# A change to a kernel

A Trainium2 kernel in raw Bass. Each change is traced through the code before it is run; then its result is given, and at the end why.

## The inputs

From the reference program:

~~~python
kernel_name = 'mk_adj_ffn_d1_adj_r2_6f88b2'
~~~

The reference program's inputs, by name, type and shape:

~~~text
x: float32 [8, 1024, 128]
adj: float32 [1024, 1024]
L0_gnn_W1: float32 [256, 128]
L0_gnn_b1: float32 [256]
L0_gnn_g1: float32 [256]
L0_gnn_be1: float32 [256]
L0_gnn_W2: float32 [128, 256]
L0_gnn_b2: float32 [128]
L0_gnn_g2: float32 [128]
L0_gnn_be2: float32 [128]
L0_ffn_Wr: float32 [128, 8]
L0_ffn_W1s: float32 [128, 512]
L0_ffn_b1s: float32 [512]
L0_ffn_W2s: float32 [512, 128]
L0_ffn_b2s: float32 [128]
L0_ffn_W1p: float32 [8, 128, 512]
L0_ffn_b1p: float32 [8, 512]
L0_ffn_W2p: float32 [8, 512, 128]
L0_ffn_b2p: float32 [8, 128]
~~~

## The kernel

This version passes the check below. Parts that the changes do not touch are left out, as marked.

~~~python
import concourse.bass as bass
from concourse import mybir
from contextlib import ExitStack
P = 128
D = 128
NODES = 1024
BATCH = 8
TOK = BATCH * NODES
CH = NODES // P
BLK = TOK // P
H = 256
HG = H // P
F = 512
FC = F // P
E = 8
T = 512
NT = TOK // T
BT = T // P
HALVES = 2
HB = BLK // HALVES
HT = NT // HALVES
TR = 256
RB = TR // P
GB = 8
GH = HB // GB
TILES = (2 * TOK // HALVES + E * (TR - 1)) // TR
NR = HALVES * TILES
STEP = 2
XGROUPS = ((0, 2), (2, 4), (4, BATCH))
LATE = 34
SUM0 = 23
ROW = D + 2
SKIP = 1 << 20
WSCALE = 256.0
EPS = 1e-5
BIG = 3.0e38
VEC = dict(b1=(0, HG), g1=(2, HG), be1=(4, HG), b2=(6, 1), g2=(7, 1), be2=(8, 1), b1s=(9, FC), b1p=(13, E * FC))
NVEC = 13 + E * FC
def build(nc, x, adj, W1, b1, g1, be1, W2, b2, g2, be2, Wr, W1s, b1s, W2s, b2s, W1p, b1p, W2p, b2p, out):
    f32, f16, i32 = mybir.dt.float32, mybir.dt.float16, mybir.dt.int32
    ALU = mybir.AluOpType
    ACT = mybir.ActivationFunctionType
    AX = mybir.AxisListType
    ds = bass.ds
    def wait_alone(engine, semaphore, value, tick):
        engine.wait_ge(semaphore, value)
        engine.sem_inc(tick, 1)
    class Experts:
        def __init__(self, engine, table):
            self.engine, self.table = engine, table
            self.regs = [engine.alloc_register(f"expert{n}") for n in range(3)]
            self.later = [engine.alloc_register(f"later{n}") for n in range(2)]
        def fetch_first(self):
            for n in range(3):
                self.engine.reg_load(self.regs[n], self.table[0:1, n:n + 1])
        def fetch(self, g):
            self.engine.load(self.later, self.table[0:1, ds(g, 2)])
        def shift(self):
            self.engine.reg_mov(self.regs[0], self.regs[2])
            for n in range(2):
                self.engine.reg_mov(self.regs[n + 1], self.later[n])
        def of(self, n):
            return self.engine.snap(self.regs[n], min_val=0, max_val=E - 1)
    ctx = ExitStack()
    with ctx:
        def sb(name, cols, dt=f32, parts=P):
            return ctx.enter_context(nc.sbuf_tensor(name, [parts, cols], dt))
        def sem(name):
            return ctx.enter_context(nc.semaphore(name))
        xres = sb("xres", BLK * D)
        region1 = sb("region1", 16384)
        region2 = sb("region2", 16384)
        misc = sb("misc", HB * ROW)
        wprep = sb("wprep", 4096)
        r1h = region1[:, :].bitcast(f16)
        at_hi, at_lo = r1h[:, 0:8192], r1h[:, 8192:16384]
        xn_hi, xn_lo = r1h[:, 16384:24576], r1h[:, 24576:32768]
        wall = r1h[:, 0:(E + 1) * 2048]
        pay0 = region1[:, 9216:9216 + HB * ROW]
        ybuf = [region1[:, 13440 + 512 * u:13952 + 512 * u] for u in range(2)]
        b2p_raw = region1[0:2, 13440:13440 + E * D]
        b2p_hi = region1[0:2, 14464:14464 + E * D // 2].bitcast(f16)
        b2p_cut = region1[0:2, 15488:15488 + E * D // 2].bitcast(f16)
        adjn = region2[:, 0:8192]
        hpre = region2
        out2 = region2[:, 0:8192]
        r2h = region2[:, 8192:16384].bitcast(f16)
        xt_hi, xt_lo = r2h[:, 0:8192], r2h[:, 8192:16384]
        h32 = region2[:, 0:FC * T]
        fh = region2[:, 2048:6144].bitcast(f16)
        h_hi = [fh[:, 4096 * u:4096 * u + 2048] for u in range(2)]
        h_lo = [fh[:, 4096 * u + 2048:4096 * u + 4096] for u in range(2)]
        xr = [region2[:, 6144 + 320 * u:6144 + 320 * u + RB * ROW] for u in range(2)]
        yr = [region2[:, 6784 + 256 * u:7040 + 256 * u] for u in range(2)]
        xrh = region2[:, 7296:7808].bitcast(f16)
        xr_hi = [xrh[:, 512 * u:512 * u + 256] for u in range(2)]
        xr_lo = [xrh[:, 512 * u + 256:512 * u + 512] for u in range(2)]
        rdest = [region2[:, 7824 + 8 * u:7824 + 8 * u + RB].bitcast(i32) for u in range(2)]
        xnf = misc[:, 0:1024]
        aggf = [misc[:, 1024 + 512 * u:1536 + 512 * u] for u in range(2)]
        mh = misc[:, 2048:3072].bitcast(f16)
        agg_hi = [mh[:, 1024 * u:1024 * u + 512] for u in range(2)]
        agg_lo = [mh[:, 1024 * u + 512:1024 * u + 1024] for u in range(2)]
        dinvrow = misc[:, 3072:4096]
        diagd = misc[:, 1024:2048]
        junk = misc[:, 0:1024]
        junkd = misc[:, 2048:2176]
        hr = [misc[:, 1024 * u:1024 * u + 1024] for u in range(2)]
        mc = misc[:, 2048:4096].bitcast(f16)
        hr_hi = [mc[:, 2048 * u:2048 * u + 1024] for u in range(2)]
        hr_lo = [mc[:, 2048 * u + 1024:2048 * u + 2048] for u in range(2)]
        pay1 = misc[:, 0:HB * ROW]
        pay = [pay0, pay1]
        yload = [[misc[:, (2 * u + k) * 1024:(2 * u + k + 1) * 1024] for k in range(2)] for u in range(2)]
        wraw = [wprep[:, 1024 * u:1024 * u + 1024] for u in range(2)]
        wph = wprep[:, 2048:4096].bitcast(f16)
        wcut = [wph[:, 2048 * u:2048 * u + 2048] for u in range(2)]
        rt = [wprep[:, 256 * n:256 * n + 256] for n in range(16)]
        ident = sb("ident_sb", P)
        onesf = sb("onesf", P)
        ones16 = sb("ones16", P, f16)
        before16 = sb("before16", P, f16)
        gw1 = sb("gw1", HG * D)
        gw2 = sb("gw2", H)
        w1t_hi, w1t_lo = sb("w1t_hi", H, f16), sb("w1t_lo", H, f16)
        w2t_hi, w2t_lo = sb("w2t_hi", H, f16), sb("w2t_lo", H, f16)
        vrows = sb("vrows", P)
        vec = sb("vec", NVEC)
        wr_sb = sb("wr_sb", E)
        wr_hi, wr_lo = sb("wr_hi", E, f16), sb("wr_lo", E, f16)
        b2s_raw = sb("b2s_raw", D, parts=2)
        b2s_cut, b2s_hi = (gw1[0:2, n * D // 2:(n + 1) * D // 2].bitcast(f16) for n in range(2))
        st = sb("st", BLK * 6)
        st_bn = sb("st_bn", HG * NT * 6)
        msum, rstd = sb("msum", BLK), sb("rstd", BLK)
        mean = sb("mean", BLK)
        ids = sb("ids", BLK, i32)
        tails = sb("tails", NR * RB * 2)
        second = [sb(f"second{s}", HB * 2) for s in range(HALVES)]
        sdiff, sm2 = sb("sdiff", BLK), sb("sm2", BLK)
        mhalf = sb("mhalf", BLK)
        csum = sb("csum", CH)
        rsum, diag, dinv = sb("rsum", CH), sb("diag", CH), sb("dinv", CH)
        bnm = sb("bnm", 2 * HG)
        bna, bnc = sb("bna", 4), sb("bnc", 4)
        bnv = sb("bnv", 4)
        desc8 = sb("desc8", E)
        tile_at = sb("tile_at", TILES)
        ones_hb = sb("ones_hb", HB)
        trash = sb("trash", RB * ROW)
        idx = [sb(f"idx{k}", BLK, i32) for k in range(2)]
        tile_f = sb("tile_f", TILES)
        tile_e = sb("tile_e", NR + 1, i32)
        small = [sb(f"small{n}", E) for n in range(4)]
        small_i = sb("small_i", E, i32)
        bank = [ctx.enter_context(nc.psum_tensor(f"bank{n}", [P, 512], f32)) for n in range(8)]
        wsc = nc.dram_tensor("weights_cut", (E + 1, P, 2048), f16, kind="Internal").ap()
        xs = nc.dram_tensor("rows_by_expert", (NR * TR, ROW), f32, kind="Internal").ap()
        ys = nc.dram_tensor("rows_by_token", (2 * TOK, D), f32, kind="Internal").ap()
        small_loaded = sem("small_loaded")
        late_loaded, b2p_loaded = sem("late_loaded"), sem("b2p_loaded")
        adj_loaded = [sem(f"adj_loaded{c}") for c in range(CH)]
        x_loaded = [sem(f"x_loaded{b}") for b in range(BATCH)]
        pool_made = sem("pool_made")
        pool_pow = sem("pool_pow")
        act_tick, pool_tick = sem("act_tick"), sem("pool_tick")
        pow_in = sem("pow_in")
        dve = sem("dve")
        act_s = sem("act_s")
        w_raw = [sem(f"w_raw{u}") for u in range(2)]
        w_cut = sem("w_cut")
        w_chain = sem("w_chain")
        w_kept = [sem(f"w_kept{u}") for u in range(2)]
        wall_loaded = sem("wall_loaded")
        trash_stored = sem("trash_stored")
        prep_t = sem("prep_t")
        prep_hi = sem("prep_hi")
        prep_ready = sem("prep_ready")
        adj_eye = sem("adj_eye")
        at_t, at_hi_done, at_lo_done = sem("at_t"), sem("at_hi_done"), sem("at_lo_done")
        colsum_done = sem("colsum_done")
        rowsum_done = sem("rowsum_done")
        diagd_done = sem("diagd_done")
        dinv_in_psum = sem("dinv_in_psum")
        xn_f, xn_h, xn_l = sem("xn_f"), sem("xn_h"), sem("xn_l")
        agg_done, agg_f, agg_h, agg_l = sem("agg_done"), sem("agg_f"), sem("agg_h"), sem("agg_l")
        up1_done, up1_out = sem("up1_done"), sem("up1_out")
        bn_ready, scale_in, wr_cut = sem("bn_ready"), sem("scale_in"), sem("wr_cut")
        c_relu, c_hi, c_lo, c_mm, c_out, c_stat = (sem(n) for n in ("c_relu", "c_hi", "c_lo", "c_mm", "c_out", "c_stat"))
        y_done, y_t, x2_done = sem("y_done"), sem("y_t"), sem("x2_done")
        row_done, row_t, xt_h, xt_l, lg_done, lg_out = (
            sem(n) for n in ("row_done", "row_t", "xt_h", "xt_l", "lg_done", "lg_out"))
        exp_in, exp_done = sem("exp_in"), sem("exp_done")
        oh_ready, rank_done, route_ready = sem("oh_ready"), sem("rank_done"), sem("route_ready")
        dispatched = [sem(f"dispatched{s}") for s in range(HALVES)]
        stats_done, ranks_out = sem("stats_done"), sem("ranks_out")
        tails_read, hi_r, bias_cut = sem("tails_read"), sem("hi_r"), sem("bias_cut")
        second_in, y_out, dest_in = sem("second_in"), sem("y_out"), sem("dest_in")
        up_done, gelu_done, lo_done, down_done, ffn_out = (
            sem(n) for n in ("up_done", "gelu_done", "lo_done", "down_done", "ffn_out"))
        xr_loaded = [sem(f"xr_loaded{u}") for u in range(2)]
        xr_t, xr_h, xr_l = sem("xr_t"), sem("xr_h"), sem("xr_l")
        returned = [sem(f"returned{u}") for u in range(2)]
        y_loaded = [sem(f"y_loaded{u}") for u in range(2)]
        y_used = sem("y_used")
        combined = sem("combined")
        stored = sem("stored")
        RING = 2
        block = ctx.enter_context(nc.Block())
        W1S, W1L, W2S, W2L = 0, 512, 1024, 1536
        NSH = NT * FC
        @block.sync
        def _(sp):
            def rows(v, n, at):
                sp.dma_start(vrows[at:at + n, :], v).then_inc(small_loaded, 16)
            rows(b1.rearrange("(g p) -> g p", p=P), HG, VEC["b1"][0])
            rows(g1.rearrange("(g p) -> g p", p=P), HG, VEC["g1"][0])
            rows(be1.rearrange("(g p) -> g p", p=P), HG, VEC["be1"][0])
            rows(b2.rearrange("(g p) -> g p", p=P), 1, VEC["b2"][0])
            rows(g2.rearrange("(g p) -> g p", p=P), 1, VEC["g2"][0])
            rows(be2.rearrange("(g p) -> g p", p=P), 1, VEC["be2"][0])
            rows(b1s.rearrange("(g p) -> g p", p=P), FC, VEC["b1s"][0])
            rows(b1p.rearrange("e (g p) -> (e g) p", p=P), E * FC, VEC["b1p"][0])
            sp.dma_start(gw1[:, :].rearrange("p (g d) -> p g d", g=HG),
                         W1.rearrange("(g p) d -> p g d", p=P)).then_inc(small_loaded, 16)
            sp.dma_start(gw2[:, :], W2).then_inc(small_loaded, 16)
            def raw(u, w1, w2):
                sp.dma_start(wraw[u][:, 0:F], w1).then_inc(w_raw[u], 16)
                sp.dma_start(wraw[u][:, F:2 * F].rearrange("p (c d) -> p c d", c=FC), w2).then_inc(w_raw[u], 16)
            def keep(u, e):
                sp.dma_start(wsc[ds(e, 1), :, :].rearrange("o p n -> (o p) n"), wcut[u]).then_inc(w_kept[u], 16)
            for c in range(CH):
                sp.dma_start(adjn[:, c * NODES:(c + 1) * NODES], adj[c * P:(c + 1) * P, :]).then_inc(adj_loaded[c], 16)
                if c == 1:
                    raw(0, W1s, W2s.rearrange("(c p) d -> p c d", p=P))
            for b in range(BATCH):
                sp.dma_start(xres[:, b * NODES:(b + 1) * NODES].rearrange("p (c d) -> p c d", c=CH),
                             x[b].rearrange("(c p) d -> p c d", p=P)).then_inc(x_loaded[b], 16)
            sp.dma_start(wr_sb[:, :], Wr).then_inc(late_loaded, 16)
            sp.dma_start(b2s_raw[:, :], b2s.rearrange("(o d) -> o d", o=1).broadcast_to((2, D))).then_inc(late_loaded, 16)
            sp.wait_ge(w_cut, 1)
            keep(0, E)
            with sp.Fori(0, E // 2) as i:
                for u in range(2):
                    raw(u, W1p[ds(2 * i + u, 1), :, :].rearrange("o p f -> (o p) f"),
                        W2p[ds(2 * i + u, 1), :, :].rearrange("o (c p) d -> p (o c) d", p=P))
                for u in range(2):
                    sp.wait_ge(w_cut, 2 * i + u + 2)
                    keep(u, 2 * i + u)
            sp.wait_ge(pool_made, 8)
            with sp.Fori(0, NR) as k:
                sp.dma_start(xs[ds(k * TR, TR), :].rearrange("(j p) n -> p j n", p=P),
                             trash[:, :].rearrange("p (j n) -> p j n", j=RB)).then_inc(trash_stored, 16)
            sp.wait_ge(agg_done, NT)
            sp.wait_ge(w_kept[0], 16 * (1 + E // 2))
            sp.wait_ge(w_kept[1], 16 * (E // 2))
            sp.dma_start(wall.rearrange("p (e n) -> p e n", e=E + 1), wsc.rearrange("e p n -> p e n")).then_inc(wall_loaded, 16)
            def load_rows(u, g, use):
                sp.wait_ge(xr_t, use)
                sp.wait_ge(tails_read, use)
                sp.dma_start(xr[u].rearrange("p (j n) -> p j n", j=RB),
                             xs[ds(g * TR, TR), :].rearrange("(j p) n -> p j n", p=P)).then_inc(xr_loaded[u], 16)
            sp.wait_ge(x2_done, NT + RING)
            sp.dma_start(b2p_raw, b2p.rearrange("(o e) d -> o (e d)", o=1).broadcast_to((2, E * D))).then_inc(b2p_loaded, 16)
            sp.wait_ge(dispatched[0], 16 * 2 * HB)
            for g in range(2):
                sp.dma_start(xr[g].rearrange("p (j n) -> p j n", j=RB),
                             xs[g * TR:(g + 1) * TR, :].rearrange("(j p) n -> p j n", p=P)).then_inc(xr_loaded[g], 16)
            with sp.Fori(1, TILES // 2) as i:
                for u in range(2):
                    load_rows(u, 2 * i + u, 2 * i + u - 1)
            load_rows(0, TILES - 1, TILES - 2)
            sp.wait_ge(dispatched[1], 16 * 2 * HB)
            load_rows(1, TILES, TILES - 1)
            def load_y(u, n):
                for k in range(2):
                    sp.dma_start(yload[u][k].rearrange("p (b d) -> p b d", b=GB),
                                 ys[ds(k * TOK + n * GB * P, GB * P), :].rearrange("(b p) d -> p b d", p=P)).then_inc(y_loaded[u], 16)
            def store(n):
                sp.dma_start(out[ds(n * GB * P, GB * P), :].rearrange("(b p) d -> p b d", p=P),
                             xres[:, ds(n * GB * D, GB * D)].rearrange("p (b d) -> p b d", b=GB)).then_inc(stored, 16)
            def load_pairs(first, end):
                with sp.Fori(first, end) as i:
                    for u in range(2):
                        load_rows(u, 2 * i + u, 2 * i + u - 1)
            def sum_step(w, n):
                load_y(w, n)
                load_pairs(SUM0 + 1 + n * STEP, SUM0 + 1 + (n + 1) * STEP)
            def store_earlier(n):
                sp.wait_ge(combined, n)
                store(n - 1)
            load_pairs((TILES + 1) // 2, SUM0 + 1)
            sp.wait_ge(returned[0], 16 * RB * (TILES + 1) // 2)
            sp.wait_ge(returned[1], 16 * RB * (TILES // 2))
            sum_step(0, 0)
            sum_step(1, 1)
            store_earlier(1)
            with sp.Fori(1, GH // 2) as m:
                for w in range(2):
                    sum_step(w, 2 * m + w)
                    store_earlier(2 * m + w)
            load_pairs(SUM0 + 1 + GH * STEP, NR // 2)
            store_earlier(GH)
            sp.wait_ge(returned[0], 16 * RB * NR // 2)
            sp.wait_ge(returned[1], 16 * RB * NR // 2)
            load_y(0, GH)
            load_y(1, GH + 1)
            with sp.Fori(GH // 2, GH - 1) as i:
                for u in range(2):
                    sp.wait_ge(combined, 2 * i + u + 1)
                    load_y(u, 2 * i + u + 2)
                    store(2 * i + u)
            for n in range(2 * GH - 2, 2 * GH):
                sp.wait_ge(combined, n + 1)
                store(n)
            sp.wait_ge(stored, 16 * (BLK // GB))
            sp.wait_ge(trash_stored, 16 * NR)
        @block.gpsimd
        def _(pool):
            pool.memset(ident[:, :], 0.0).then_inc(pool_made, 1)
            pool.memset(before16[:, :], 1.0).then_inc(pool_made, 1)
            pool.wait_ge(pool_made, 2)
            pool.affine_select(out=ident[:, :], in_=ident[:, :], compare_op=ALU.not_equal, fill=1.0,
                               base=0, pattern=[[-1, P]], channel_multiplier=1).then_inc(pool_made, 1)
            pool.affine_select(out=before16[:, :], in_=before16[:, :], compare_op=ALU.is_gt, fill=0.0,
                               base=0, pattern=[[1, P]], channel_multiplier=-1).then_inc(pool_made, 1)
            pool.memset(onesf[:, :], 1.0)
            pool.memset(ones16[:, :], 1.0)
            pool.memset(ones_hb[:, :], 1.0)
            pool.memset(mhalf[:, :], -0.5).then_inc(pool_made, 1)
            pool.iota(desc8[:, :], [[-1, E]], base=E, channel_multiplier=0, allow_small_or_imprecise_dtypes=True)
            pool.iota(tile_at[:, :], [[TR, TILES]], base=0, channel_multiplier=0,
                      allow_small_or_imprecise_dtypes=True).then_inc(pool_made, 1)
            pool.memset(tile_e[:, NR:NR + 1], 0)
            pool.memset(trash[:, :], 0.0).then_inc(pool_made, 1)
            pool.wait_ge(pool_made, 7)
            tv = trash[:, :].rearrange("p (j n) -> p j n", j=RB)
            pool.iota(tv[:, :, D:D + 1].bitcast(i32), [[P, RB], [0, 1]], base=SKIP, channel_multiplier=1).then_inc(pool_made, 1)
            def inverse_root(o, v, n, turn):
                pool.wait_ge(pow_in, turn)
                pool.tensor_tensor(o, v, mhalf[:, 0:n], ALU.pow).then_inc(pool_pow, 1)
            pool.iota(ids[:, :], [[P, BLK]], base=0, channel_multiplier=1).then_inc(pool_made, 1)
            def cut(u, turn, kept):
                v = wraw[u].rearrange("p (w f) -> p w f", w=2)
                parts = wcut[u].rearrange("p (w s f) -> p w s f", w=2, s=2)
                wait_alone(pool, w_raw[u], 32 * turn, pool_tick)
                pool.tensor_scalar(v, v, WSCALE, None, ALU.mult).then_inc(w_chain, 1)
                if kept is not None:
                    pool.wait_ge(w_kept[u], kept)
                return v, parts
            def cut2(u, v, parts, c):
                wait_alone(pool, w_chain, c + 1, pool_tick)
                pool.tensor_copy(parts[:, :, 0, :], v).then_inc(w_chain, 1)
                pool.wait_ge(w_chain, c + 2)
                pool.tensor_tensor(parts[:, :, 1, :], v, parts[:, :, 0, :], ALU.subtract).then_inc(w_cut, 1)
            v, parts = cut(0, 1, None)
            cut2(0, v, parts, 0)
            def batch_root(b, turn):
                inverse_root(rstd[:, b * CH:(b + 1) * CH], sm2[:, b * CH:(b + 1) * CH], CH, turn)
            batch_root(0, 1)
            inverse_root(dinv[:, :], diag[:, :], CH, 2)
            batch_root(1, 1)
            for n, (b0, b1) in enumerate(XGROUPS[1:]):
                for b in range(b0, b1):
                    batch_root(b, 3 + n)
            v, parts = cut(0, 2, 16)
            cut2(0, v, parts, 2)
            v, parts = cut(1, 1, None)
            cut2(1, v, parts, 4)
            with pool.Fori(1, E // 2) as i:
                for u in range(2):
                    v, parts = cut(u, i + (2 if u == 0 else 1), 16 * i + (16 if u == 0 else 0))
                    cut2(u, v, parts, 4 * i + 2 * u + 2)
            inverse_root(bna[:, 0:HG], bnv[:, 0:HG], HG, 5)
            inverse_root(bna[:, HG:HG + 1], bnv[:, HG:HG + 1], 1, 6)
            for s in range(HALVES):
                inverse_root(rstd[:, s * HB:(s + 1) * HB], sm2[:, s * HB:(s + 1) * HB], HB, 7 + s)
            pool.wait_ge(trash_stored, 16 * NR)
            def dispatch(s, k, n):
                blk = s * HB + n
                pool.indirect_dma_start(xs, bass.IndirectOffsetOnAxis(idx[k][:, blk:blk + 1], 0),
                                        pay[s][:, n * ROW:(n + 1) * ROW], None).then_inc(dispatched[s], 16)
            def second_tails(s):
                pool.wait_ge(dispatched[s], 16 * HB)
                pv = pay[s].rearrange("p (b n) -> p b n", n=ROW)
                pool.tensor_copy(pv[:, :, D:ROW], second[s][:, :].rearrange("p (b n) -> p b n", n=2)).then_inc(second_in, 1)
                pool.wait_ge(second_in, s + 1)
            def give_back(u, g):
                wait_alone(pool, y_out, g + 1 + RING, pool_tick)
                wait_alone(pool, dest_in, g + 1, pool_tick)
                for j in range(RB):
                    pool.indirect_dma_start(ys, bass.IndirectOffsetOnAxis(rdest[u][:, j:j + 1], 0),
                                            yr[u][:, j * D:(j + 1) * D], None,
                                            bounds_check=2 * TOK - 1, oob_is_err=False).then_inc(returned[u], 16)
            pool.wait_ge(route_ready, 1)
            for n in range(HB):
                dispatch(0, 0, n)
            second_tails(0)
            for n in range(HB):
                dispatch(0, 1, n)
            pool.wait_ge(route_ready, 2)
            for n in range(2 * HB - LATE):
                dispatch(1, 0, n)
            for g in range(LATE):
                give_back(g % 2, g)
                n = 2 * HB - LATE + g
                if n == HB:
                    second_tails(1)
                dispatch(1, n // HB, n % HB)
            with pool.Fori(LATE // 2, NR // 2) as i:
                for u in range(2):
                    give_back(u, 2 * i + u)
        @block.scalar
        def _(act):
            act.sem_inc(c_out, RING)
            act.sem_inc(gelu_done, FC)
# ... lines 417 to 433 left out
            def xn_high(b):
                wait_alone(act, xn_f, b + 1, act_tick)
                nc.scalar.activation(xn_hi[:, ds(b * NODES, NODES)], xnf, ACT.Copy).then_inc(xn_h, 1)
            def agg_high(u, t):
                act.wait_ge(agg_f, t + 1)
                nc.scalar.activation(agg_hi[u], aggf[u], ACT.Copy).then_inc(agg_h, 1)
            def hidden_out(u, t):
                for g in range(HG):
                    wait_alone(act, up1_done, 2 * t + g + 1, act_tick)
                    nc.scalar.activation(hpre[:, ds(g * TOK + t * T, T)], bank[2 + 2 * u + g][:, :], ACT.Identity,
                                         bias=vec[:, g:g + 1], scale=1.0 / WSCALE).then_inc(up1_out, 1)
# ... lines 445 to 450 left out
            def aggregated(b):
                agg_high(1, 2 * b + 1)
                hidden_out(0, 2 * b)
                agg_high(0, 2 * b + 2)
                hidden_out(1, 2 * b + 1)
            aggregated(0)
            with act.Fori(1, BATCH - 1) as b:
                xn_high(b + 1)
                aggregated(b)
# ... lines 460 to 463 left out
            def relu(u, t):
                wait_alone(act, c_lo, t + 1, act_tick)
                for g in range(HG):
                    nc.scalar.activation(hr[u][:, g * T:(g + 1) * T], hpre[:, ds(g * TOK + t * T, T)], ACT.Relu,
                                         bias=bnc[:, g:g + 1], scale=bna[:, g:g + 1]).then_inc(c_relu, 1)
            def second_out(u, t):
                wait_alone(act, c_mm, t + 1 + RING, act_tick)
                nc.scalar.activation(out2[:, ds(t * T, T)], bank[u][:, :], ACT.Identity,
                                     bias=vec[:, 6:7], scale=1.0 / WSCALE).then_inc(c_out, 1)
            relu(0, 0)
            relu(1, 1)
            with act.Fori(0, NT // 2 - 1) as i:
                for u in range(2):
                    relu(u, 2 * i + u + 2)
# ... lines 478 to 480 left out
            act.wait_ge(bn_ready, 2)
            with act.Fori(0, NT // 4) as q:
                for k in range(4):
                    wait_alone(act, y_t, 4 * q + k + 1, act_tick)
                    nc.scalar.activation(ybuf[k % 2], out2[:, ds((4 * q + k) * T, T)], ACT.Identity,
                                         bias=bnc[:, HG:HG + 1], scale=bna[:, HG:HG + 1]).then_inc(y_done, 1)
            def rows_high(b_, t):
                wait_alone(act, row_t, t + 1, act_tick)
                nc.scalar.activation(xt_hi[:, ds(t * T, T)], b_[:, :], ACT.Copy).then_inc(xt_h, 1)
            def exponentials(s):
                act.wait_ge(exp_in, s + 1)
                nc.scalar.activation(rt[3], rt[2], ACT.Exp).then_inc(exp_done, 1)
            with act.Fori(0, HT // 2) as i:
                for u in range(2):
                    rows_high(bank[2 + u], 2 * i + u)
            exponentials(0)
            def gelu_shared(u, t, c):
                act.wait_ge(up_done, FC * t + c + 1)
                act.wait_ge(lo_done, FC * t + c + 1)
                nc.scalar.activation(h32[:, c * T:(c + 1) * T], bank[c][:, :], ACT.Gelu,
                                     bias=vec[:, VEC["b1s"][0] + c:VEC["b1s"][0] + c + 1], scale=1.0 / WSCALE)
                nc.scalar.activation(h_hi[u][:, c * T:(c + 1) * T], bank[c][:, :], ACT.Gelu,
                                     bias=vec[:, VEC["b1s"][0] + c:VEC["b1s"][0] + c + 1],
                                     scale=1.0 / WSCALE).then_inc(gelu_done, 1)
            def gelus_shared(u, t):
                act.wait_ge(down_done, t + 1)
                for c in range(FC):
                    gelu_shared(u, t, c)
            gelus_shared(0, 0)
            with act.Fori(0, HT // 2) as i:
                for u in range(2):
                    rows_high(bank[6], HT + 2 * i + u)
                    gelus_shared(1 - u, 2 * i + u + 1)
            gelus_shared(1, HT + 1)
            exponentials(1)
            with act.Fori(HT // 2 + 1, NT // 2) as i:
                for u in range(2):
                    gelus_shared(u, 2 * i + u)
            def row_high(u, g):
                act.wait_ge(xr_t, g + 1)
                nc.scalar.activation(xr_hi[u], bank[6 + u][:, 0:TR], ACT.Copy).then_inc(xr_h, 1)
            experts = Experts(act, tile_e)
            def gelu_routed(g, number, chunks=range(FC)):
                e = experts.of(number)
                for c in chunks:
                    act.wait_ge(up_done, NSH + FC * g + c + 1)
                    wait_alone(act, lo_done, NSH + FC * g + c + 1, act_tick)
                    nc.scalar.activation(h32[:, c * TR:(c + 1) * TR], bank[c][:, 0:TR], ACT.Gelu,
                                         bias=vec[:, ds(e * FC + VEC["b1p"][0] + c, 1)],
                                         scale=1.0 / WSCALE).then_inc(gelu_done, 1)
            def weighted_out(u, g, free):
                if free is not None:
                    wait_alone(act, returned[u], free, act_tick)
                wait_alone(act, down_done, NT + g + 1 + RING, act_tick)
                for j in range(RB):
                    ins = nc.scalar.activation(yr[u][:, j * D:(j + 1) * D], bank[4 + u][:, j * D:(j + 1) * D], ACT.Copy,
                                               scale=tails[:, ds(g * RB * 2 + 2 * j + 1, 1)])
                ins.then_inc(y_out, 1)
# ... lines 539 to 559 left out
            act_pair(1)
            with act.Fori(2, NR // 2 - 1) as i:
                act_pair(i)
            last = NR // 2 - 1
# ... lines 564 to 568 left out
        def _(v):
            count = [0]
            def link(ins, base=None):
                count[0] += 1
                ins.then_inc(dve, 1)
                v.wait_ge(dve, count[0] if base is None else base + count[0])
# ... lines 575 to 581 left out
            def at_low(c):
                lov = at_lo.rearrange("p (m n) -> p m n", m=CH)
                hiv = at_hi.rearrange("p (m n) -> p m n", m=CH)
                for h in range(2):
                    v.wait_ge(at_hi_done, 2 * c + h + 1)
                    tt(lov[:, 4 * h:4 * h + 4, c * P:(c + 1) * P],
                       bank[2 * (c % 2) + h][:, :].rearrange("p (m n) -> p m n", m=4),
                       hiv[:, 4 * h:4 * h + 4, c * P:(c + 1) * P], ALU.subtract).then_inc(at_lo_done, 1)
            def variance(b0, n, base=None):
                sv = st[:, :].rearrange("p (b s) -> p b s", s=6)[:, b0:b0 + n, :]
                w = slice(b0, b0 + n)
                tt(msum[:, w], sv[:, :, 1], sv[:, :, 4], ALU.add)
                tt(sm2[:, w], sv[:, :, 2], sv[:, :, 5], ALU.add)
                link(tt(sdiff[:, w], sv[:, :, 1], sv[:, :, 4], ALU.subtract), base)
                ts(mean[:, w], msum[:, w], 0.5, None, ALU.mult)
                link(stt(sdiff[:, w], sdiff[:, w], D / 4.0, sdiff[:, w], ALU.mult, ALU.mult), base)
                link(tt(sm2[:, w], sm2[:, w], sdiff[:, w], ALU.add), base)
                ts(sm2[:, w], sm2[:, w], 1.0 / D, EPS, ALU.mult, ALU.add).then_inc(pow_in, 1)
            def norm_stats(b):
                v.wait_ge(x_loaded[b], 16)
                for n in range(b * CH, (b + 1) * CH):
                    ins = nc.vector.bn_stats(st[:, 6 * n:6 * n + 6], xres[:, n * D:(n + 1) * D])
                return ins
# ... lines 605 to 626 left out
            def group_stats(n):
                b0, b1 = XGROUPS[n]
                for b in range(b0, b1):
                    ins = norm_stats(b)
                link(ins)
                variance(b0 * CH, (b1 - b0) * CH)
# ... lines 633 to 642 left out
            def normalised_low(b):
                v.wait_ge(xn_h, b + 1)
                tt(xn_lo[:, ds(b * NODES, NODES)], xnf, xn_hi[:, ds(b * NODES, NODES)], ALU.subtract).then_inc(xn_l, 1)
            def agg_low(u, t, wait_free):
                v.wait_ge(agg_done, t + 1)
                if wait_free:
                    v.wait_ge(up1_done, 2 * t - 2)
                tt(aggf[u], bank[u][:, :], dinvrow[:, u * T:(u + 1) * T], ALU.mult).then_inc(agg_f, 1)
                v.wait_ge(agg_h, t + 1)
                tt(agg_lo[u], aggf[u], agg_hi[u], ALU.subtract).then_inc(agg_l, 1)
            def hidden_stats(t):
                v.wait_ge(up1_out, 2 * t + 2)
                for g in range(HG):
                    ins = nc.vector.bn_stats(st_bn[:, ds((g * NT + t) * 6, 6)], hpre[:, ds(g * TOK + t * T, T)])
                return ins
# ... lines 658 to 670 left out
            agg_low(0, 2, True)
            with v.Fori(1, BATCH - 1) as b:
                normalise(b + 1)
                hidden_stats(2 * b - 1)
# ... lines 675 to 689 left out
            def c_low(u, t):
                v.wait_ge(c_relu, 2 * t + 2)
                v.wait_ge(c_mm, t + 1)
                nc.vector.tensor_copy(hr_hi[u], hr[u]).then_inc(c_hi, 1)
                v.wait_ge(c_hi, t + 1)
                tt(hr_lo[u], hr[u], hr_hi[u], ALU.subtract).then_inc(c_lo, 1)
            def c_stats(t):
                v.wait_ge(c_out, t + 1 + RING)
                return nc.vector.bn_stats(st_bn[:, ds(t * 6, 6)], out2[:, ds(t * T, T)])
            c_low(0, 0)
            c_low(1, 1)
            with v.Fori(0, NT // 2 - 1) as i:
                for u in range(2):
                    c_low(u, 2 * i + u + 2)
# ... lines 704 to 712 left out
            def add_x(u, t):
                v.wait_ge(y_t, t + 1 + RING)
                tile = xres[:, ds(t * T, T)]
                tt(tile, tile, bank[u][:, :], ALU.add).then_inc(x2_done, 1)
            def x2_stats(t):
                v.wait_ge(x2_done, t + 1 + RING)
                for j in range(BT):
                    ins = nc.vector.bn_stats(st[:, ds((t * BT + j) * 6, 6)], xres[:, ds(t * T + j * D, D)])
                ins.then_inc(stats_done, 1)
# ... lines 722 to 724 left out
            def cut_bias(raw, hi, parts):
                link(ts(raw, raw, -WSCALE, None, ALU.mult))
                link(nc.vector.tensor_copy(hi, raw))
                return stt(parts, hi, ident[0:2, 1:2], raw, ALU.mult, ALU.subtract)
# ... lines 729 to 737 left out
            def rows_out(s, t, tl):
                for j in range(BT):
                    n = t * BT + j
                    ins = ts(pay[s][:, ds((tl * BT + j) * ROW, D)], xres[:, ds(n * D, D)], mean[:, ds(n, 1)], rstd[:, ds(n, 1)],
                             ALU.subtract, ALU.mult)
                ins.then_inc(row_done, 1)
            def rows_low(b_, t):
                v.wait_ge(xt_h, t + 1)
                tt(xt_lo[:, ds(t * T, T)], b_[:, :], xt_hi[:, ds(t * T, T)], ALU.subtract).then_inc(xt_l, 1)
            def logits_out(b_, t, tl):
                v.wait_ge(lg_done, t + 1 + RING)
                ts(rt[0][:, ds(tl * BT * E, BT * E)], b_[:, 0:BT * E], 1.0 / WSCALE, None, ALU.mult).then_inc(lg_out, 1)
            def eb(ap):
                return ap.rearrange("p (b o) -> p b o", o=1).broadcast_to((P, HB, E))
            def be(ap):
                return ap.rearrange("p (o e) -> p o e", o=1).broadcast_to((P, HB, E))
            def three(ap):
                return ap.rearrange("p (b e) -> p b e", e=E)
            reduce = nc.vector.tensor_reduce
            L, Z, X, EX = rt[0], rt[1], rt[2], rt[3]
# ... lines 758 to 797 left out
            def take_ranks(s):
                v.wait_ge(rank_done, s + 1)
                nc.vector.tensor_copy(rt[11].rearrange("p (e b) -> p b e", e=E), three(total))
                nc.vector.tensor_copy(rt[12], total)
                nc.vector.tensor_copy(rt[7], rank).then_inc(ranks_out, 1)
# ... lines 803 to 847 left out
            def shared_low(u, t, c):
                v.wait_ge(gelu_done, FC * (t + 1) + c + 1)
                tt(h_lo[u][:, c * T:(c + 1) * T], h32[:, c * T:(c + 1) * T], h_hi[u][:, c * T:(c + 1) * T],
                   ALU.subtract).then_inc(lo_done, 1)
            def shared_out(u, t):
                tile = xres[:, ds(t * T, T)]
                v.wait_ge(down_done, t + 1 + RING)
                stt(tile, bank[4 + u][:, :], 1.0 / WSCALE, tile, ALU.mult, ALU.add).then_inc(ffn_out, 1)
            def shared_step(u, t):
                for c in range(FC):
                    shared_low(1 - u, t + 1, c)
                shared_out(u, t)
            def both_step(u, t, more):
                rows_low(bank[6], HT + t)
                if more:
                    rows_out(1, HT + t + 1, t + 1)
                for c in range(FC):
                    shared_low(1 - u, t + 1, c)
                logits_out(bank[7], HT + t, t)
                shared_out(u, t)
            v.wait_ge(pool_pow, BATCH + 5)
            rows_out(1, HT, 0)
            weigh(0)
            bases(0)
            for c in range(FC):
                shared_low(0, 0, c)
            both_step(0, 0, True)
            place(0)
            both_step(1, 1, True)
            with v.Fori(1, HT // 2 - 1) as i:
                for u in range(2):
                    both_step(u, 2 * i + u, True)
            both_step(0, HT - 2, True)
            both_step(1, HT - 1, False)
            choose(1)
            shared_step(0, HT)
            weigh(1)
            shared_step(1, HT + 1)
            take_ranks(1)
            bases(1)
            shared_step(0, HT + 2)
            place(1)
            shared_step(1, HT + 3)
            v.wait_ge(b2p_loaded, 16)
            cut_bias(b2p_raw, b2p_hi, b2p_cut).then_inc(bias_cut, 1)
            with v.Fori(HT // 2 + 2, NT // 2 - 1) as i:
                for u in range(2):
                    shared_step(u, 2 * i + u)
            shared_step(0, NT - 2)
            def keep_tails(u, g, turn):
                v.wait_ge(xr_loaded[u], 16 * turn)
                xv = xr[u].rearrange("p (j n) -> p j n", j=RB)
                nc.vector.tensor_copy(tails[:, ds(g * RB * 2, RB * 2)].rearrange("p (j n) -> p j n", j=RB),
                                      xv[:, :, D:ROW]).then_inc(tails_read, 1)
            def row_low(u, g):
                v.wait_ge(xr_h, g + 1)
                tt(xr_lo[u], bank[6 + u][:, 0:TR], xr_hi[u], ALU.subtract).then_inc(xr_l, 1)
            def routed_dest(u, g, free):
                if free is not None:
                    v.wait_ge(returned[u], free)
                v.wait_ge(tails_read, g + 1)
                tg = tails[:, ds(g * RB * 2, RB * 2)].rearrange("p (j n) -> p j n", j=RB)
                nc.vector.tensor_copy(rdest[u], tg[:, :, 0].bitcast(i32)).then_inc(dest_in, 1)
            def cut_high(u, g, n):
                w = slice(2 * n * TR, (2 * n + 2) * TR)
                if n == 0:
                    v.wait_ge(down_done, NT + g + 1)
                v.wait_ge(gelu_done, NSH + FC * (g + 1) + 2 * n + 2)
                nc.vector.tensor_copy(h_hi[u][:, w], h32[:, w]).then_inc(hi_r, 1)
            def cut_low(u, g, n):
                w = slice(2 * n * TR, (2 * n + 2) * TR)
                v.wait_ge(hi_r, 2 * g + n + 1)
                tt(h_lo[u][:, w], h32[:, w], h_hi[u][:, w], ALU.subtract).then_inc(lo_done, 2)
            def routed_cut(u, g):
                for n in range(2):
                    cut_high(u, g, n)
                    cut_low(u, g, n)
            def routed_step(u, g, free, turn):
                row_low(u, g + 2)
                cut_high(1 - u, g + 1, 0)
                keep_tails(u, g + 2, turn)
                cut_low(1 - u, g + 1, 0)
                cut_high(1 - u, g + 1, 1)
                routed_dest(u, g, free)
                cut_low(1 - u, g + 1, 1)
            def combine(u, n, turn):
                v.wait_ge(y_loaded[u], 32 * turn)
                acc = xres[:, ds(n * GB * D, GB * D)]
                tt(acc, acc, yload[u][0], ALU.add).then_inc(y_used, 1)
                v.wait_ge(y_used, n + 1)
                tt(acc, acc, yload[u][1], ALU.add).then_inc(combined, 1)
            for g in range(2):
                keep_tails(g, g, 1)
                row_low(g, g)
            shared_out(1, NT - 1)
            routed_cut(0, 0)
            for g in range(2):
                routed_step(g, g, None, 2)
            def tiles_pair(i):
                for u in range(2):
                    routed_step(u, 2 * i + u, 16 * RB * i, i + 2)
            with v.Fori(1, SUM0) as i:
                tiles_pair(i)
            with v.Fori(0, GH // 2) as m:
                for w in range(2):
                    with v.Fori(0, STEP) as k:
                        tiles_pair(SUM0 + (2 * m + w) * STEP + k)
                    combine(w, 2 * m + w, m + 1)
            with v.Fori(SUM0 + GH * STEP, NR // 2 - 1) as i:
                tiles_pair(i)
            routed_cut(1, NR - 1)
            routed_dest(0, NR - 2, 16 * RB * (NR // 2 - 1))
            routed_dest(1, NR - 1, 16 * RB * (NR // 2 - 1))
            with v.Fori(GH // 2, GH) as i:
                for u in range(2):
                    combine(u, 2 * i + u, i + 1)
        @block.tensor
        def _(pe):
            mm, transpose = nc.tensor.matmul, nc.tensor.transpose
            for ring in (c_mm, y_t, lg_done, down_done):
                pe.sem_inc(ring, RING)
            def three_pass(o, l, r, start, stop, last_inc=None):
                (lh, ll), (rh, rl) = l, r
                mm(o, lh, rh, start=start, stop=False)
                mm(o, lh, rl, start=False, stop=False)
                return mm(o, ll, rh, start=False, stop=stop)
            pe.wait_ge(small_loaded, 16 * 10)
            pe.wait_ge(pool_made, 5)
            transpose(bank[7][:, 0:NVEC], vrows[0:NVEC, :], ident[0:NVEC, 0:NVEC])
            for g in range(HG):
                transpose(bank[6][:, g * P:(g + 1) * P], gw1[:, g * D:(g + 1) * D], ident[:, :])
                ins = transpose(bank[6][:, H + g * P:H + (g + 1) * P], gw2[:, g * P:(g + 1) * P], ident[:, :])
            ins.then_inc(prep_t, 1)
            for c in range(CH):
                pe.wait_ge(adj_eye, c + 1)
                if c >= 2:
                    pe.wait_ge(at_lo_done, 2 * c - 2)
                for h in range(2):
                    for m in range(4):
                        k = 4 * h + m
                        ins = transpose(bank[2 * (c % 2) + h][:, m * P:(m + 1) * P],
                                        adjn[:, c * NODES + k * P:c * NODES + (k + 1) * P], ident[:, :])
                    ins.then_inc(at_t, 1)
                for h in range(2):
                    ins = mm(bank[4 + h][:, :], onesf[:, :], adjn[:, c * NODES + h * T:c * NODES + (h + 1) * T],
                             start=(c == 0), stop=(c == CH - 1))
            ins.then_inc(colsum_done, 1)
            def aggregate(u, b, t, free):
                pe.wait_ge(xn_l, b + 1)
                if free is not None:
                    pe.wait_ge(agg_f, free)
                for m in range(CH):
                    l = (xn_hi[:, ds((b * CH + m) * D, D)], xn_lo[:, ds((b * CH + m) * D, D)])
                    w = slice(m * NODES + u * T, m * NODES + (u + 1) * T)
                    ins = three_pass(bank[u][:, :], l, (at_hi[:, w], at_lo[:, w]), m == 0, m == CH - 1)
                ins.then_inc(agg_done, 1)
            def first_product(u, t, free):
                pe.wait_ge(agg_l, t + 1)
                if free is not None:
                    pe.wait_ge(up1_out, free)
                for g in range(HG):
                    w = slice(g * P, (g + 1) * P)
                    three_pass(bank[2 + 2 * u + g][:, :], (w1t_hi[:, w], w1t_lo[:, w]), (agg_hi[u], agg_lo[u]),
                               True, True).then_inc(up1_done, 1)
            pe.wait_ge(at_lo_done, 2 * CH)
            aggregate(0, 0, 0, None)
            pe.wait_ge(diagd_done, 1)
            pe.wait_ge(prep_ready, 1)
            for h in range(2):
                ins = mm(bank[6 + h][:, :], onesf[:, :], diagd[:, h * T:(h + 1) * T], start=True, stop=True)
            ins.then_inc(dinv_in_psum, 1)
            aggregate(1, 0, 1, None)
            first_product(0, 0, None)
            aggregate(0, 1, 2, 1)
            first_product(1, 1, None)
            with pe.Fori(1, BATCH - 1) as b:
                aggregate(1, b, 2 * b + 1, 2 * b)
                first_product(0, 2 * b, 4 * b - 2)
                aggregate(0, b + 1, 2 * b + 2, 2 * b + 1)
                first_product(1, 2 * b + 1, 4 * b)
            aggregate(1, BATCH - 1, NT - 1, NT - 2)
            first_product(0, NT - 2, 2 * NT - 6)
            first_product(1, NT - 1, 2 * NT - 4)
            with pe.Fori(0, NT // 2) as i:
                for u in range(2):
                    t = 2 * i + u
                    pe.wait_ge(c_lo, t + 1 + RING)
                    pe.wait_ge(c_out, t + 1)
                    for g in range(HG):
                        w = slice(g * P, (g + 1) * P)
                        r = (hr_hi[u][:, g * T:(g + 1) * T], hr_lo[u][:, g * T:(g + 1) * T])
                        ins = three_pass(bank[u][:, :], (w2t_hi[:, w], w2t_lo[:, w]), r, g == 0, g == HG - 1)
                    ins.then_inc(c_mm, 1)
            with pe.Fori(0, NT // 2) as i:
                for u in range(2):
                    t = 2 * i + u
                    pe.wait_ge(y_done, t + 1)
                    pe.wait_ge(x2_done, t + 1)
                    for j in range(BT):
                        ins = transpose(bank[u][:, j * P:(j + 1) * P], ybuf[u][:, j * P:(j + 1) * P], ident[:, :])
                    ins.then_inc(y_t, 1)
            pe.wait_ge(wr_cut, 1)
            def rows_t(s, b_, tl, free):
                t = s * HT + tl
                pe.wait_ge(row_done, t + 1)
                pe.wait_ge(xt_l, free)
                for j in range(BT):
                    ins = transpose(b_[:, j * P:(j + 1) * P], pay[s][:, (tl * BT + j) * ROW:(tl * BT + j) * ROW + D], ident[:, :])
                ins.then_inc(row_t, 1)
            def logits(b_, t, free):
                pe.wait_ge(xt_l, t + 1 + RING)
                pe.wait_ge(lg_out, free)
                for j in range(BT):
                    w = slice(t * T + j * P, t * T + (j + 1) * P)
                    ins = three_pass(b_[:, j * E:(j + 1) * E], (xt_hi[:, w], xt_lo[:, w]),
                                     (wr_hi[:, :], wr_lo[:, :]), True, True)
                ins.then_inc(lg_done, 1)
            def ranks(s):
                pe.wait_ge(oh_ready, s + 1)
                oh16 = rt[6].bitcast(f16)[:, 0:HB * E]
                mm(bank[6][:, 0:HB * E], before16[:, :], oh16, start=True, stop=True)
                mm(bank[7][:, 0:HB * E], ones16[:, :], oh16, start=True, stop=True).then_inc(rank_done, 1)
# ... lines 1070 to 1077 left out
            SW = E * 2048
            def shared_up(t):
                for c in range(FC):
                    pe.wait_ge(gelu_done, FC * t + c + 1)
                    a, b_ = SW + W1S + c * P, SW + W1L + c * P
                    three_pass(bank[c][:, :], (wall[:, a:a + P], wall[:, b_:b_ + P]),
                               (xt_hi[:, ds(t * T, T)], xt_lo[:, ds(t * T, T)]), True, True).then_inc(up_done, 1)
# ... lines 1085 to 1112 left out
            shared_down(1, HT + 1)
            with pe.Fori(HT // 2 + 1, NT // 2 - 1) as i:
                for u in range(2):
                    shared_up(2 * i + u + 1)
                    shared_down(u, 2 * i + u)
            shared_up(NT - 1)
            def routed_t(u, g, turn):
                pe.wait_ge(xr_loaded[u], 16 * turn)
                pe.wait_ge(xr_l, g + 1)
                for j in range(RB):
                    ins = transpose(bank[6 + u][:, j * P:(j + 1) * P], xr[u][:, j * ROW:j * ROW + D], ident[:, :])
                ins.then_inc(xr_t, 1)
            def up_part(u, g, e, c):
                l = (wall[:, ds(e * 2048 + W1S + c * P, P)], wall[:, ds(e * 2048 + W1L + c * P, P)])
                three_pass(bank[c][:, 0:TR], l, (xr_hi[u], xr_lo[u]), True, True).then_inc(up_done, 1)
            def down_part(u, e, j, c):
                if c == 0:
                    mm(bank[4 + u][:, j * D:(j + 1) * D], ones16[0:2, :], b2p_cut[:, ds(e * D, D)], start=True, stop=False)
                l = tuple(h[:, c * TR + j * P:c * TR + (j + 1) * P] for h in (h_hi[u], h_lo[u]))
                r = (wall[:, ds(e * 2048 + W2S + c * D, D)], wall[:, ds(e * 2048 + W2L + c * D, D)])
                return three_pass(bank[4 + u][:, j * D:(j + 1) * D], l, r, False, c == FC - 1)
            def routed_up(u, g, number):
                e = experts.of(number)
                pe.wait_ge(gelu_done, NSH + FC * (g + 1))
                pe.wait_ge(xr_l, g + 1 + RING)
                for c in range(FC):
                    up_part(u, g, e, c)
            def routed_down(u, g, number):
                e = experts.of(number)
                pe.wait_ge(lo_done, NSH + FC * (g + 2))
                pe.wait_ge(y_out, g + 1)
                for j in range(RB):
                    for c in range(FC):
                        ins = down_part(u, e, j, c)
                ins.then_inc(down_done, 1)
# ... lines 1148 to 1166 left out
            pe.wait_ge(ffn_out, NT + RING)
            with pe.Fori(0, NR // 2 - 1) as i:
                for u in range(2):
                    routed_t(u, 2 * i + u + 2, i + 2)
# ... lines 1171 to 1177 left out
INS = ["x", "adj"] + [f"L0_gnn_{n}" for n in ("W1", "b1", "g1", "be1", "W2", "b2", "g2", "be2")] + \
      [f"L0_ffn_{n}" for n in ("Wr", "W1s", "b1s", "W2s", "b2s", "W1p", "b1p", "W2p", "b2p")]
def kernel(**inputs):
# ... lines 1181 to 1186 left out
    for name in INS:
        a = np.ascontiguousarray(inputs[name])
        arrays[f"in_{name}"] = a
        args.append(nc.dram_tensor(f"in_{name}", a.shape, _mybir.dt.from_np(a.dtype), kind="ExternalInput").ap())
    out = nc.dram_tensor("result", (TOK, D), _mybir.dt.float32, kind="ExternalOutput").ap()
# ... lines 1192 to 1195 left out
~~~

## The check

Each version is built for the chip and then run in the instruction-level simulator with its race detector on. The run must end, and the outputs must be finite and agree with the reference within bounds. A version can fail by a data race, a semaphore race, a deadlock, NaN or inf, wrong values, a read of memory that it has not written, or a refusal by the build. The simulator fills memory that was never written with NaN and refuses most reads of bytes that still belong to an earlier tile.

## Change 1, to the kernel above

~~~diff
--- before.py
+++ after.py
@@ -27,7 +27,7 @@
 NR = HALVES * TILES
 STEP = 2
 XGROUPS = ((0, 2), (2, 4), (4, BATCH))
-LATE = 34
+LATE = 38
 SUM0 = 23
 ROW = D + 2
 SKIP = 1 << 20
~~~

### Trace

1. The diff has one hunk: `LATE` goes from 34 to 38. Only the gpsimd block uses it, in the up-front count `2 * HB - LATE`, the interleaved loop `for g in range(LATE)`, and the tail loop `pool.Fori(LATE // 2, NR // 2)`. It moves `dispatch(1, ...)` against `give_back`, which touches `dispatched[1]`, `y_out`, `dest_in`, `returned[u]`, `second_in`, pay1, xs and ys.

2. Constants: BLK = 64, HB = 32, so 2*HB = 64. TILES = (8192 + 2040)//256 = 39, since 10232/256 is 39.97. NR = 78. Up-front dispatches fall from 30 to 26. The interleaved loop covers g = 0..37 with n = 26..63. The tail is Fori(19, 39), which is g = 38..77. Does any tile or block drop out? 26 + 38 = 64 dispatches and 38 + 40 = 78 give-backs, so the coverage is complete, and `g % 2` keeps the same parity as `u`.

3. Does `second_tails(1)` still come at the right place? n == 32 at g = 6. By then 26 + 6 = 32 dispatches have been issued, so `pool.wait_ge(dispatched[s], 16 * HB)` asks 512 and receives 512. Its copy into pay1 follows that completion, and `second_in` is waited on before the k = 1 dispatches. That part holds.

4. When is the last dispatch issued? In the loop `give_back(g % 2, g)` precedes `dispatch(1, n // HB, n % HB)`. n = 63 belongs to g = 37, so before `give_back(37)` finishes its waits, only 26 + 37 = 63 dispatches exist and `dispatched[1]` can reach at most 1008.

5. Who needs the full 1024? Sync preloads tiles 0 and 1, loops `sp.Fori(1, TILES // 2)` = i 1..18 for tiles 2..37, then runs `load_rows(0, TILES - 1, TILES - 2)` for tile 38. Then comes `sp.wait_ge(dispatched[1], 16 * 2 * HB)`, which is 1024, and only after it `load_rows(1, TILES, TILES - 1)` for tile 39. While sync stands there, `xr_loaded[1]` has loads of tiles 1, 3, ..., 37, which is 19 loads or 304.

6. Can `give_back(1, 37)` proceed without tile 39? It waits `dest_in` >= g + 1 = 38. The printed increment is in `routed_dest`, one per tile, so the 38th is `routed_dest(1, 37, ...)`. It is called by `routed_step(1, 37, 288, 20)` inside `tiles_pair(18)`, in the loop `v.Fori(1, SUM0)` with SUM0 = 23.

7. The order inside `routed_step(u, g, free, turn)` is `row_low(u, g + 2)`, `cut_high(1 - u, g + 1, 0)`, `keep_tails(u, g + 2, turn)`, `cut_low`, `cut_high`, then `routed_dest(u, g, free)`. For g = 37, `keep_tails(1, 39, 20)` waits `xr_loaded[1]` >= 320, while 304 is the most available. The earlier `row_low(1, 39)` waits `xr_h` >= 40, which rests on `xr_t` of tile 39 and so on PE `routed_t(1, 39, 20)`, waiting for the same 320. VectorE cannot pass either wait to reach `routed_dest(37)`.

8. The cycle is therefore: Pool at `give_back(37)` needs `dest_in` 38; VectorE needs tile 39 loaded; sync needs `dispatched[1]` 1024; the last 16 come from dispatch 63, queued in Pool program order behind `give_back(37)`. Is there another source for `dispatched[1]`? Only `dispatch` increments it, and no other engine issues it.

9. Does the earlier value escape by the same arithmetic? With 34, the last interleaved give-back is g = 33, whose `routed_step` asks for tile 35, loaded by sync at i = 17 before the wait. Tile 38 is the last one available, so a give-back up to g = 36 is safe and g = 37 is the first that is not. This agrees with the passing code and places the break just at 38.

10. Do the earlier trips reach that point cleanly? g = 0 needs tile 2, g = 20 needs tile 22, and g = 36 needs tile 38, all loaded from half 0 rows without `dispatched[1]`. Fewer early dispatches leave pay1 in use longer, but the printed writes to misc by `load_y` sit behind sync's 1024 wait, so no overwrite comes first. The PE and act routed loop bodies are partly left out. The cycle does not depend on them, because `keep_tails` alone closes it.

11. Forecast: the run stops at tile 37 of the routed phase, with Pool, VectorE and sync each waiting on the next. It is certain on every schedule, since the order is program order on each engine, and no race or wrong value is met sooner in the printed lines.

Verdict before the run: it deadlocks (chance of passing: 2 in 100).

### Result

The version deadlocked.

~~~text
DeadlockException: Deadlock detected!
simulate(): machine quiescent with 7 timeline(s) still parked — deadlock:
  Core 0: PE waits for SP, SP waits for PL, PL waits for ACT, ACT waits for PE.
  The program has branches, so an instruction said to be still to come may never run.
  Core 0: PE is stuck at I-6808 (EventSemaphore, just before kernel.py:1123): xr_loaded1 (Sem193) is 304 and must be >= 320. SP I-184 (DMACopy, kernel.py:261) would add 16, but comes 1 instruction after I-183, where SP is stuck; 6 more instructions would add to it.
  Core 0: SP is stuck at I-183 (EventSemaphore, just before kernel.py:261): dispatched1 (Sem178) is 992 and must be >= 1024. PL I-1300 (DMACopy, kernel.py:381) would add 16, but comes 7 instructions after I-1289, where PL is stuck; 1 more instruction would add to it.
  Core 0: PL is stuck at I-1289 (EventSemaphore, just before kernel.py:392): y_out (Sem185) is 38 and must be >= 39. ACT I-2263 (Activation, kernel.py:536) adds 1 on each pass of its loop, and ACT is stuck in that loop at I-2295; 4 more instructions would add to it.
  Core 0: ACT is stuck at I-2295 (Activation, kernel.py:521): xr_t (Sem194) is 39 and must be >= 40. PE I-6647 (Matmult, kernel.py:1123) adds 1 on each pass of its loop, and PE is stuck in that loop at I-6808; 1 more instruction would add to it.
  Core 0: DVE is stuck at I-4042 (TensorTensor, kernel.py:904): xr_h (Sem195) is 39 and must be >= 40. ACT I-2201 (Activation, kernel.py:521) adds 1 on each pass of its loop, and ACT is stuck in that loop at I-2295; 1 more instruction would add to it.
~~~

## Trying a fix

Step 8 has the ring of waits, but the message puts it one tile earlier and through ACT. PL holds dispatched1 at 992 = 16 * (26 + 36), so it stands in give_back(36), where y_out must be 36 + 1 + RING = 39 and is 38. ACT stands at row_high for tile 39 (xr_t 39, needs 40), likely ahead of weighted_out for tile 36 in the left-out act_pair. PE needs xr_loaded1 = 320 for that tile, and SP loads it only after dispatched1 = 1024. LATE = 38 put dispatches 62 and 63 behind give_back(36) and give_back(37). All 64 must be issued before give_back(36). Letting the last two follow give_back(35) does that and keeps 26 up front and 38 late; a smaller LATE would undo the change.

~~~diff
--- before.py
+++ after.py
@@ -403,10 +403,11 @@
                 dispatch(1, 0, n)
             for g in range(LATE):
-                give_back(g % 2, g)
+                if g < LATE - 2:
+                    give_back(g % 2, g)
                 n = 2 * HB - LATE + g
                 if n == HB:
                     second_tails(1)
                 dispatch(1, n // HB, n % HB)
-            with pool.Fori(LATE // 2, NR // 2) as i:
+            with pool.Fori(LATE // 2 - 1, NR // 2) as i:
                 for u in range(2):
                     give_back(u, 2 * i + u)
~~~

Give-backs 0 to 35 were already passed in the failed run, and dispatches 61, 62 and 63 now follow number 35, so dispatched1 reaches 1024 and SP loads tile 39. Fori(18, 39) then covers tiles 36 to 77 with the same parity, and 36 + 42 = 78. second_tails(1) still falls at g = 6. The remaining risk is a later fault in left-out lines, but every semaphore total is unchanged, so it weighs little. Chance of passing: 94 in 100.

The patched version passed the check.

The run confirms that the check passes once dispatches 62 and 63 no longer wait behind give-backs 36 and 37; it was not run on a chip. The patch cures the fault. It gives up a give-back ahead of each of the last two dispatches. "a smaller LATE would undo the change" is too strong: 36 would undo only part of it. The value must be even, because the tail starts at give-back `2 * (LATE // 2)`: 35 would repeat give-back 34. The order inside `act_pair` was a guess at left-out lines.

## Why change 1 failed

The rule comes from the code and the message: an engine passes no wait in its own stream, so work that feeds a wait must not queue behind work needing what that wait releases. Before the change, `LATE = 34` made g = 33 the last give-back ahead of the final dispatch, which kept the lines clear. A chip would hang too (not run), since the Trainium skill's "Debugging Trainium Hangs" names an unsatisfiable set of semaphore waits as a cause.

The trace in hindsight. Steps 5 and 8 decided it: the last dispatches queue behind a give-back that needs tile 39. The cycle is real, but its first stop was misplaced.
Step 6, "`routed_step(1, 37, 288, 20)`": `free` is `16 * RB * i`, 16 * 2 * 18 = 576, not 288; the slip does not bear on the cycle.
Step 8, "Pool at `give_back(37)` needs `dest_in` 38": the Pool stopped at g = 36 on `y_out`.
Step 9, "a give-back up to g = 36 is safe and g = 37 is the first that is not": g = 36 already blocks, so `LATE = 37` would likely deadlock as well (not run).
Step 10, "g = 36 needs tile 38": ACT needs tile 39 first. "The cycle does not depend on them" is also false of the reported ring, which runs through PE and ACT.
Step 11, "stops at tile 37" with "Pool, VectorE and sync": it stops at 36, through PE, SP, Pool and ACT.
The trace left `y_out` untraced; its order sits in `act_pair`, whose body is not printed.

To carry over. When a change moves queued work behind more waits on one engine, take the last moved item and follow every wait ahead of it, here both `y_out` and `dest_in`, through each engine's lookahead to any load gated on that same item's completion.
